# A change to a kernel

A Trainium2 kernel in raw Bass. Each change is traced through the code before it is run; then its result is given, and at the end why.

## The inputs

From the reference program:

~~~python
kernel_name = 'mk_metaformer_d1_conv_nchw512_r2_cfd832'
~~~

The reference program's inputs, by name, type and shape:

~~~text
x: float32 [128, 256, 9, 9]
L0_conv_alpha: float32 [1]
L0_conv_sa_key_w: float32 [256, 1, 3, 3]
L0_conv_sa_key_bn: float32 [4, 256]
L0_conv_sa_att_w1: float32 [256, 16, 1, 1]
L0_conv_sa_att_bn: float32 [4, 256]
L0_conv_sa_att_w2: float32 [32, 8, 1, 1]
L0_conv_sa_att_b2: float32 [32]
L0_conv_se_key_w: float32 [81, 1, 9]
L0_conv_se_key_b: float32 [81]
L0_conv_se_att_w1: float32 [81, 162]
L0_conv_se_att_bn: float32 [4, 81]
L0_conv_se_att_w2: float32 [9, 81]
L0_conv_se_att_b2: float32 [9]
L0_conv_se_val_w: float32 [256, 1, 3, 3]
L0_conv_se_val_b: float32 [256]
L0_ffn_Wr: float32 [8, 256]
L0_ffn_br: float32 [8]
L0_ffn_W1: float32 [8, 256, 512]
L0_ffn_b1: float32 [8, 512]
L0_ffn_W2: float32 [8, 512, 256]
L0_ffn_b2: float32 [8, 256]
~~~

## The kernel

This version passes the check below. Parts that the changes do not touch are left out, as marked.

~~~python
import concourse.bass as bass
from concourse import mybir
from contextlib import ExitStack
BS, C, H, W = 128, 256, 9, 9
HW = H * W
HALVES = C // 128
PIX = 3
PIX_TURNS = HW // PIX
D = 9
EXPERTS, HID = 8, 512
BN_EPS, LN_C_EPS, LN_T_EPS = 1e-5, 1e-6, 1e-5
G = 4
GROUPS = BS // G
PAIRS = GROUPS // 2
TOK = G * HW
SUBS = 3
ROWS = SUBS * 128
TURNS = BS * HW // ROWS
KB = HID // 128
QUAD = 4
QUADS = C // QUAD
DEPTH = 4
CHUNK = 32
AUX = 4624
TAP_ROWS = 64 + 11
PIECE = 512
PIECES = EXPERTS * 4
WSCALE = 64.0
SLOTS = 256
REGION = BS * HW + SLOTS
MOST = (2 * BS * HW + EXPERTS * (SLOTS - 1)) // SLOTS
TILES = MOST + MOST % 2
BAND0, BAND1 = 132, 160
ZLEN = 264
BAND1_START = 96
CREDIT = 2
CREDITED = """k1_c k1_ev tr_c xt_c xb_c v_c ks_c pt_c e_c x1_c fin_c gel_c cv_p mb_p tq_p st_v0 st_v1
              st_v2 st_v3 lg_p raw_p msk_c t_c band_p w2_p xft_c lgr_c rl_p sent0 sent1 sent2 yst0 yst1 yo_c
              back_p""".split()
def metaformer_kernel(nc, x, taps, tap_bn, tap_rows, toeplitz_mask, ident, band_masks, rot_masks, zstrings,
                      key_bias, se_w1, se_bn, se_w2, sa_w1, sa_bn, sa_w2, sa_b2, alpha, router, router_bias,
                      lower, before, region_start, turn, ffn_w, ffn_b1, ffn_b2, out):
    fp32, fp16, bf16 = mybir.dt.float32, mybir.dt.float16, mybir.dt.bfloat16
    ALU, ACT, AX = mybir.AluOpType, mybir.ActivationFunctionType, mybir.AxisListType
    ctx = ExitStack()
    with ctx:
        def sb(name, shape, dt=fp32):
            return ctx.enter_context(nc.sbuf_tensor(name, shape, dt))
        def sem(name):
            return ctx.enter_context(nc.semaphore(name))
        def dram(name, shape):
            return nc.dram_tensor(name, shape, fp32, kind="Internal").ap()
        xn_d, k1_d, v_d, ks_d = (dram(n, [BS, C * HW]) for n in ("xn_d", "k1_d", "v_d", "ks_d"))
        rows_d = dram("rows_d", [EXPERTS * REGION + SLOTS, C])
        y_d = dram("y_d", [TILES * SLOTS, C])
        u_d = dram("u_d", [HW, 128, 136])
        ident_s = sb("ident_s", [128, 128])
        band_s = sb("band_s", [128, BAND0 + BAND1])
# ... lines 59 to 73 left out
        before_s = sb("before_s", [128, 128])
        ones_s = sb("ones_s", [128, 128])
        region_s = sb("region_s", [128, EXPERTS])
        turn_s = sb("turn_s", [1, TILES])
        big = sb("big", [128, C * HW])
        pool_ = sb("pool_", [128, C * HW])
        cursor = [0]
        def take(parts, *dims):
            n = 1
            for d in dims:
                n *= d
            a = pool_[0:parts, cursor[0]:cursor[0] + n]
            cursor[0] += n
            assert cursor[0] <= C * HW
            names = "abcde"[:len(dims)]
            if len(dims) > 1:
                a = a.rearrange(f"p ({' '.join(names)}) -> p {' '.join(names)}",
                                **{m: d for m, d in zip(names, dims)})
            return a
        aux = sb("aux", [128, AUX])
        aux_at = [0]
        def take_aux(parts, *dims, dt=fp32):
            n = 1
            for d in dims:
                n *= d
            words = n if dt != fp16 else n // 2
            a = aux[0:parts, aux_at[0]:aux_at[0] + words]
            aux_at[0] += words
            assert aux_at[0] <= AUX
            a = a if dt == fp32 else a.bitcast(dt)
            names = "abcde"[:len(dims)]
            if len(dims) > 1:
                a = a.rearrange(f"p ({' '.join(names)}) -> p {' '.join(names)}",
                                **{m: d for m, d in zip(names, dims)})
            return a
# ... lines 109 to 112 left out
        kb_s = take_aux(128, HW)
        ps = ctx.enter_context(nc.psum_tensor("ps", [128, 8, 512], fp32))
# ... lines 115 to 127 left out
        aux_at[0] = 0
# ... lines 129 to 148 left out
        w_s = take(128, PIECES * PIECE).bitcast(fp16).rearrange("p (s n) -> p s n", s=2)
        b2_s = take(128, EXPERTS * C)
        stage_at = cursor[0]
        rin_s = take(128, 2, 2, C)
        yo_s = take(128, 2, 2, C)
        stage_s = pool_[:, stage_at:stage_at + 3 * PIECE].rearrange("p (a n) -> p a n", a=3)
        i32, u32 = mybir.dt.int32, mybir.dt.uint32
        pos_s = sb("pos_s", [128, TURNS * 6])
        wt_s = sb("wt_s", [128, TURNS * 6])
        idx_s = sb("idx_s", [128, SUBS, 6], u32)
        base_s = sb("base_s", [128, EXPERTS])
        til_s = sb("til_s", [128, 4, EXPERTS])
        tili_s = sb("tili_s", [128, 2, EXPERTS], i32)
        tabi_s = sb("tabi_s", [1, 2, TILES], i32)
        aux_at[0] = 0
        xf_s = take_aux(128, 3, SUBS, C)
        xs_s = [take_aux(128, HALVES, ROWS) for _ in range(2)]
        xs_at = stage_at + 3 * PIECE
        xs_s.append(pool_[:, xs_at:xs_at + HALVES * ROWS].rearrange("p (h t) -> p h t", h=HALVES))
        bs_s = take_aux(128, 3, SUBS, 10)
# ... lines 169 to 171 left out
        tot_s = take_aux(128, EXPERTS)
        at_s = take_aux(128, SUBS, EXPERTS)
        pick_s = take_aux(128, 4, 3, EXPERTS)
        aux_at[0] = 3 * SUBS * C
        tab_s = take_aux(1, 4, TILES)
        tcmp_s = take_aux(1, 2, TILES, EXPERTS)
        zero_s = take_aux(128, 2, C)
        aux_at[0] = 0
        xh_s = take_aux(128, 2, 2, HALVES * SLOTS, dt=fp16)
        hf_s = take_aux(128, KB * SLOTS)
        hh_s = take_aux(128, 2, 2, KB, SLOTS, dt=fp16)
        step_s = take_aux(128, 2, TURNS * 6)
        aux_at[0] = 0
        got_s = take_aux(128, 2, 6, C)
        mix_s = take_aux(128, SUBS, C)
        names = """tapc_c settle_g settle_v settle_p var_c root_c win_out w_in x_in0 x_in1 bn_c norm xn_out
                   k1_out0 k1_outm k1_out1 u_in0 u_in1 xp_c xb_c tr_c xt_c k1_c k1_ev tab_in mask_in tab_c xq_c rk_in0
                   rk_in1 mb_p mb_e0 mb_e1 tq_p pt_c cv_p v_c ks_c r1_c st_v0 st_v1 st_v2 st_v3 ch_d ch_g kq_in0
                   kq_in1 c_in0 c_in1 v_in0 v_in1 t_c se1_p a_c lg_p lgs_c ex_c ar_c arx_c raw_p msk_c sa1_p a2_c
                   l2_p l2m_c e_c band_p x1_c phase_a wst_in0 wst_in1 wst_in2 whi_c wlo_c b2_in rm_p rw_c xs_c
                   t1_p rl_p lgr_c var2_c ln_c rstd_c nmr_c probs_c ex2_c tot_c tri_p xft_c idx_c sent0 sent1
                   sent2 scat0 scat1 scat2 ends_c base_c pad_out tab_r rin0 rin1 tt_p xhi_c xlo_c h_p gel_c hhi_c
                   hlo_c w2_p yo_c yst0 yst1 idx2_c gat0 gat1 mx0_c mix_c back_p fin_c out_s""".split()
        S = {n: sem(n) for n in names}
        def by_pixel(buf):
            return buf[:, :].rearrange("b (c p) -> b p c", p=HW)
        x1_s = big[:, :].rearrange("p (h t) -> p h t", h=HALVES)
        W_IN = 16 * 19
        block = ctx.enter_context(nc.Block())
        @block.sync
        def _(sp):
# ... lines 203 to 206 left out
            for dst, src in ((ident_s[:, :], ident), (band_s[:, :], band_masks), (rot_s[:, :], rot_masks),
                             (alpha_s[:, 0:1], alpha), (se_w1_s[:, :, :], se_w1), (se_w2_s[:, :], se_w2),
                             (se_bn_s[:, :], se_bn), (sa_w1_s[:, :, :, :], sa_w1), (sa_w2_s[:, :, :], sa_w2),
                             (sa_bn_s[:, :, :], sa_bn), (sa_b2_s[:, :], sa_b2), (router_s[:, :, :], router),
                             (router_bias_s[:, :], router_bias), (lower_s[:, :], lower), (b1_s[:, :], ffn_b1),
                             (before_s[:, :], before),
                             (region_s[:, :], region_start), (turn_s[:, :], turn), (kb_s[:, :], key_bias)):
                sp.dma_start(dst, src).then_inc(S["w_in"], 16)
                n += 1
            assert 16 * n == W_IN
# ... lines 217 to 291 left out
            sp.dma_start(rows_d[EXPERTS * REGION:, :].rearrange("(s q) c -> q s c", q=128),
                         zero_s[:, :, :]).then_inc(S["pad_out"], 16)
            sp.wait_ge(S["pad_out"], 16 * (EXPERTS + 1))
            for k in range(3):
                sp.wait_ge(S[f"scat{k}"], 96 * (TURNS // 3))
            sp.wait_ge(S["base_c"], 1)
            sp.wait_ge(S["wlo_c"], PIECES)
            def load_rows(t, par):
                row = sp.value_load(tabi_s[0:1, 0, bass.ds(t, 1)], min_val=0, max_val=EXPERTS * REGION)
                sp.dma_start(rin_s[:, par], rows_d[bass.ds(row, SLOTS), :]
                             .rearrange("(s q) c -> q s c", q=128)).then_inc(S[f"rin{par}"], 16)
            def store_rows(t, par):
                sp.dma_start(y_d[bass.ds(t * SLOTS, SLOTS), :].rearrange("(s q) c -> q s c", q=128),
                             yo_s[:, par]).then_inc(S[f"yst{par}"], 16)
            load_rows(0, 0)
            load_rows(1, 1)
            for t in range(2):
                sp.wait_ge(S["tt_p"], t + 1)
                load_rows(t + 2, t)
            with sp.Fori(1, TILES // 2 - 1) as i:
                for par in range(2):
                    t = i * 2 + par
                    sp.wait_ge(S["tt_p"], t + 1)
                    load_rows(t + 2, par)
                    sp.wait_ge(S["yo_c"], t - 1 + CREDIT)
                    store_rows(t - 2, par)
            for t in range(TILES - 4, TILES):
                sp.wait_ge(S["yo_c"], t + 1 + CREDIT)
                store_rows(t, t % 2)
            for g in range(GROUPS):
                turns = -(-(g + 1) * TOK // ROWS)
                sp.wait_ge(S["fin_c"], turns + CREDIT)
                for h in range(HALVES):
                    sp.dma_start(out[g * G:(g + 1) * G, h * 128 * HW:(h + 1) * 128 * HW]
                                 .rearrange("b (c p) -> c b p", p=HW),
                                 x1_s[:, h, g * TOK:(g + 1) * TOK]
                                 .rearrange("c (b p) -> c b p", p=HW)).then_inc(S["out_s"], 16)
            sp.wait_ge(S["out_s"], 16 * HALVES * GROUPS)
        @block.tensor
        def _(pe):
            pe.wait_ge(S["w_in"], W_IN)
            def turn_pixels(i, par):
                pe.wait_ge(S["xp_c"], i + 1)
# ... lines 335 to 535 left out
            def up(t, par, first=False):
                e = pe.value_load(tabi_s[0:1, 1, bass.ds(t, 1)], min_val=0, max_val=EXPERTS - 1)
                pe.wait_ge(S["xlo_c"], t + 1)
                if not first:
                    pe.wait_ge(S["gel_c"], 4 * (t - 1) + CREDIT)
                pe.sem_inc(S["settle_p"], 1)
                for j in range(KB):
                    o = ps[:, 2 + 2 * par + j // 2, (j % 2) * SLOTS:(j % 2 + 1) * SLOTS]
                    n = 0
                    for k in range(HALVES):
                        for a, b in ((0, 0), (0, 1), (1, 0)):
                            last = nc.tensor.matmul(o, w_s[:, a, bass.ds(e * (4 * PIECE) + (k * HID + j * 128), 128)],
                                                    xh_s[:, par, b, k * SLOTS:(k + 1) * SLOTS],
                                                    start=n == 0, stop=n == 5)
                            n += 1
                    last.then_inc(S["h_p"], 1)
            def down(t, par):
                e = pe.value_load(tabi_s[0:1, 1, bass.ds(t, 1)], min_val=0, max_val=EXPERTS - 1)
                pe.wait_ge(S["hlo_c"], t + 1)
                pe.wait_ge(S["yo_c"], t - 1 + CREDIT)
                for s in range(2):
                    n = 0
                    for j in range(KB):
                        for a, b in ((0, 0), (0, 1), (1, 0)):
                            last = nc.tensor.matmul(ps[:, 6 + par, s * C:(s + 1) * C],
                                                    hh_s[:, par, a, j, s * 128:(s + 1) * 128],
                                                    w_s[:, b, bass.ds(e * (4 * PIECE) + (2 * PIECE + j * C), C)],
                                                    start=n == 0, stop=n == 11)
                            n += 1
                last.then_inc(S["w2_p"], 1)
# ... lines 566 to 576 left out
            up(TILES - 1, 1)
            down(TILES - 2, 0)
            down(TILES - 1, 1)
            with pe.Fori(0, TURNS) as g:
                pe.wait_ge(S["mix_c"], g + 1)
                pe.wait_ge(S["fin_c"], g + CREDIT)
                for h in range(HALVES):
                    for s in range(SUBS):
                        last = nc.tensor.transpose(ps[:, h, s * 128:(s + 1) * 128], mix_s[:, s, h * 128:(h + 1) * 128],
                                                   ident_s[0:128, 0:128])
                last.then_inc(S["back_p"], 1)
        @block.vector
        def _(dve):
            done = {"before": 0, "links": 0, "roots": 0}
            def start(ins):
                done["links"] += 1
                ins.then_inc(S["ch_d"], 1)
            def settled():
                dve.wait_ge(S["ch_d"], done["before"] + done["links"])
            def link(ins):
                start(ins)
                settled()
# ... lines 599 to 634 left out
                dve.sem_inc(S["settle_v"], 1)
# ... lines 636 to 727 left out
            def x1_rows(g):
                return x1_s[:, :, bass.ds(g * TOK, TOK)]
# ... lines 730 to 804 left out
            def low_piece(n, slot):
                dve.wait_ge(S["whi_c"], n + 1)
                cols = bass.ds(n * PIECE, PIECE)
                nc.vector.scalar_tensor_tensor(w_s[:, 1, cols], stage_s[:, slot], WSCALE, w_s[:, 0, cols],
                                               ALU.mult, ALU.subtract).then_inc(S["wlo_c"], 1)
# ... lines 810 to 814 left out
                dve.sem_inc(S["settle_v"], 1)
# ... lines 816 to 824 left out
            def router_turn(r, i, slot, ahead=True):
# ... lines 826 to 889 left out
                link(ins)
                dve.wait_ge(S[f"sent{slot}"], i + CREDIT)
                dve.sem_inc(S["settle_v"], 1)
                nc.vector.tensor_copy(idx_s[:, slot, :], pos_s[:, bass.ds(r * 6, 6)]).then_inc(S["idx_c"], 1)
            dve.wait_ge(S["t1_p"], 1)
            for s in range(SUBS):
                ins = row_part(0, s)
# ... lines 897 to 906 left out
            done["before"], done["links"] = base + per_r * (TURNS - 3), 0
            for r in range(TURNS - 3, TURNS):
                router_turn(r, r // 3, r % 3, ahead=r + 1 < TURNS)
            nc.vector.memset(zero_s[:, :, :], 0.0)
            nc.vector.tensor_copy(tili_s[:, 1, :], base_s[:, :]).then_inc(S["ends_c"], 1)
            for n in range(TURNS, PIECES):
                low_piece(n, n % 3)
            cnt, tiles, ends, delta = (til_s[:, k, :] for k in range(4))
            link(nc.vector.tensor_tensor(cnt, base_s[:, :], region_s[0:128, :], ALU.subtract))
            link(nc.vector.tensor_scalar(cnt, cnt, float(SLOTS - 1), None, ALU.add))
            link(nc.vector.tensor_copy(tili_s[:, 0, :], cnt))
# ... lines 918 to 920 left out
            link(nc.vector.tensor_copy(ends, tiles))
            for e in range(1, EXPERTS):
                link(nc.vector.tensor_tensor(ends[:, e:e + 1], ends[:, e:e + 1], ends[:, e - 1:e], ALU.add))
            link(nc.vector.tensor_tensor(delta, ends, tiles, ALU.subtract))
            link(nc.vector.scalar_tensor_tensor(delta, delta, float(SLOTS), region_s[0:128, :], ALU.mult, ALU.subtract))
            link(nc.vector.tensor_tensor(cnt[:, 1:EXPERTS], delta[:, 1:EXPERTS], delta[:, 0:EXPERTS - 1], ALU.subtract))
            full = [1, TILES, EXPERTS]
            link(nc.vector.tensor_tensor(tcmp_s[:, 0], ends[0:1, :].unsqueeze(1).to_broadcast(full),
                                         turn_s[:, :].unsqueeze(2).to_broadcast(full), ALU.is_le))
# ... lines 930 to 940 left out
            for k in range(3):
                dve.wait_ge(S[f"scat{k}"], 96 * (TURNS // 3))
            dve.wait_ge(S["pad_out"], 16 * (EXPERTS + 1))
            dve.wait_ge(S["b2_in"], 16)
            dve.sem_inc(S["tab_r"], 1)
            def split_rows(t, par):
                dve.wait_ge(S["xhi_c"], t + 1)
                nc.vector.tensor_tensor(xh_s[:, par, 1, :], ps[:, par, :], xh_s[:, par, 0, :],
                                        ALU.subtract).then_inc(S["xlo_c"], 1)
            def split_hidden(t, par):
                dve.wait_ge(S["gel_c"], 4 * (t + 1) + CREDIT)
                hi, lo = (hh_s[:, par, k].rearrange("p j n -> p (j n)") for k in range(2))
                nc.vector.tensor_copy(hi, hf_s).then_inc(S["hhi_c"], 1)
                dve.wait_ge(S["hhi_c"], t + 1)
                nc.vector.tensor_tensor(lo, hf_s, hi, ALU.subtract).then_inc(S["hlo_c"], 1)
            def scaled_rows(t, par, k):
                e = dve.value_load(tabi_s[0:1, 1, bass.ds(t, 1)], min_val=0, max_val=EXPERTS - 1)
                dve.wait_ge(S["w2_p"], t + 1 + CREDIT)
                dve.wait_ge(S[f"yst{par}"], 16 * k + CREDIT)
                nc.vector.scalar_tensor_tensor(yo_s[:, par], ps[:, 6 + par, :].rearrange("p (s c) -> p s c", s=2),
                                               1.0 / WSCALE, b2_s[:, bass.ds(e * C, C)].unsqueeze(1)
                                               .to_broadcast([128, 2, C]), ALU.mult, ALU.add).then_inc(S["yo_c"], 1)
            split_rows(0, 0)
            split_rows(1, 1)
            pos, new, other = pos_s[:, :], step_s[:, 0, :], step_s[:, 1, :]
            link(nc.vector.tensor_scalar(new, pos, delta[:, 0:1], None, ALU.add))
            for e in range(1, EXPERTS):
                link(nc.vector.tensor_scalar(other, pos, float(e * REGION), cnt[:, e:e + 1], ALU.is_ge, ALU.mult))
                link(nc.vector.tensor_tensor(new, new, other, ALU.add))
            link(nc.vector.tensor_copy(pos, new))
            with dve.Fori(0, TILES // 2 - 1) as i:
                for k in range(2):
                    t = i * 2 + 1 + k
                    split_hidden(t - 1, k)
                    dve.wait_ge(S["h_p"], 4 * t)
                    split_rows(t + 1, k)
                    scaled_rows(t - 1, k, i)
            for t in range(TILES - 2, TILES):
                split_hidden(t, t % 2)
                scaled_rows(t, t % 2, t // 2)
            def ask(g, par):
                dve.sem_inc(S["settle_v"], 1)
                nc.vector.tensor_copy(idx_s[:, par, :], pos_s[:, bass.ds(g * 6, 6)]).then_inc(S["idx2_c"], 1)
            def combine(g, par, come):
                dve.wait_ge(S[f"gat{par}"], 96 * come)
                dve.wait_ge(S["back_p"], g + CREDIT)
                dve.sem_inc(S["settle_v"], 1)
                w0, w1 = (wt_s[:, bass.ds(g * 6 + 3 * k, 3)].unsqueeze(2).to_broadcast([128, SUBS, C]) for k in range(2))
                nc.vector.tensor_tensor(mix_s[:, :, :], got_s[:, par, 0:3, :], w0, ALU.mult).then_inc(S["mx0_c"], 1)
                nc.vector.tensor_tensor(got_s[:, par, 3:6, :], got_s[:, par, 3:6, :], w1, ALU.mult).then_inc(S["mx0_c"], 1)
                dve.wait_ge(S["mx0_c"], 2 * g + 2)
                nc.vector.tensor_tensor(mix_s[:, :, :], mix_s[:, :, :], got_s[:, par, 3:6, :],
                                        ALU.add).then_inc(S["mix_c"], 1)
                dve.wait_ge(S["mix_c"], g + 1)
            def finish(g):
                x1 = x1_s[:, :, bass.ds(g * ROWS, ROWS)]
                dve.wait_ge(S["back_p"], g + 1 + CREDIT)
                nc.vector.tensor_tensor(x1, x1, ps[:, 0:2, 0:ROWS], ALU.add).then_inc(S["fin_c"], 1)
            ask(0, 0)
            ask(1, 1)
            with dve.Fori(0, TURNS // 2 - 1) as i:
                for par in range(2):
                    combine(i * 2 + par, par, i + 1)
                    ask(i * 2 + par + 2, par)
                    finish(i * 2 + par)
            for g in range(TURNS - 3, TURNS):
                combine(g, g % 2, g // 2 + 1)
                if g == TURNS - 3:
                    ask(TURNS - 1, g % 2)
                finish(g)
        @block.scalar
        def _(act):
            act.wait_ge(S["var_c"], 1)
# ... lines 1014 to 1105 left out
            def deviations(r, slot):
# ... lines 1107 to 1109 left out
                act.wait_ge(S["ln_c"], r + 1)
                nc.scalar.activation(v, v, ACT.Exp, scale=-0.5).then_inc(S["rstd_c"], 1)
            def rows(r, i, slot):
                act.wait_ge(S["nmr_c"], r + 1)
                act.wait_ge(S[f"sent{slot}"], i + CREDIT)
                for s in range(SUBS):
                    ins = nc.scalar.activation(xf_s[:, slot, s, :], ps[:, 2 * slot + s // 2, (s % 2) * C:(s % 2 + 1) * C],
                                               ACT.Identity, bias=bs_s[:, slot, s, 9:10], scale=bs_s[:, slot, s, 8:9])
                ins.then_inc(S["xft_c"], 1)
            def high_piece(n, slot, come):
                act.wait_ge(S[f"wst_in{slot}"], 16 * come)
                nc.scalar.activation(w_s[:, 0, bass.ds(n * PIECE, PIECE)], stage_s[:, slot], ACT.Copy,
                                     scale=WSCALE).then_inc(S["whi_c"], 1)
            def act_turn(r, i, slot, ahead=2):
                if ahead > 1:
# ... lines 1125 to 1143 left out
            def high_rows(t, par, first=False):
                act.wait_ge(S["tt_p"], t + 1)
                if not first:
                    act.wait_ge(S["h_p"], 4 * (t - 1))
                nc.scalar.activation(xh_s[:, par, 0, :], ps[:, par, :], ACT.Copy).then_inc(S["xhi_c"], 1)
            def gelu(t, par, first=False):
                e = act.value_load(tabi_s[0:1, 1, bass.ds(t, 1)], min_val=0, max_val=EXPERTS - 1)
                if not first:
                    act.wait_ge(S["hlo_c"], t)
                for j in range(KB):
                    act.wait_ge(S["h_p"], 4 * t + j // 2 * 2 + 2)
                    nc.scalar.activation(hf_s[:, j * SLOTS:(j + 1) * SLOTS],
                                         ps[:, 2 + 2 * par + j // 2, (j % 2) * SLOTS:(j % 2 + 1) * SLOTS], ACT.Gelu,
                                         bias=b1_s[:, bass.ds(e * KB + j, 1)], scale=1.0 / WSCALE).then_inc(S["gel_c"], 1)
            high_rows(0, 0, first=True)
            high_rows(1, 1, first=True)
# ... lines 1160 to 1163 left out
                    high_rows(t + 1, k)
                    gelu(t, 1 - k)
            gelu(TILES - 1, 1)
        @block.gpsimd
        def _(pool):
            for n in CREDITED:
                pool.sem_inc(S[n], CREDIT)
            pool.wait_ge(S["w_in"], W_IN)
            def settle():
                pool.sem_inc(S["settle_g"], 1)
            pool.wait_ge(S["tab_c"], 1)
            with pool.Fori(0, QUADS // 2) as i:
                for par in range(2):
# ... lines 1177 to 1196 left out
            def scatter(r, i, slot, relay=True):
                pool.wait_ge(S["xft_c"], r + 1 + CREDIT)
                pool.wait_ge(S["idx_c"], r + 1)
                settle()
                for k in range(6):
                    nc.gpsimd.indirect_dma_start(
                        out=rows_d[:, :], out_offset=bass.IndirectOffsetOnAxis(ap=idx_s[:, slot, k:k + 1], axis=0),
                        in_=xf_s[:, slot, k % 3, :], in_offset=None).then_inc(S[f"scat{slot}"], 16)
                if relay:
                    before, come = (slot + 2) % 3, (i + 1 if slot else i)
                    pool.wait_ge(S[f"scat{before}"], 96 * come)
                    pool.sem_inc(S[f"sent{before}"], 1)
            for r in range(3):
                scatter(r, 0, r, relay=r > 0)
            with pool.Fori(1, TURNS // 3) as i:
                for k in range(3):
                    scatter(i * 3 + k, i, k)
            for par in range(2):
                pool.wait_ge(S[f"yst{par}"], 16 * (TILES // 2) + CREDIT)
            pool.wait_ge(S["w2_p"], TILES + CREDIT)
            def gather(r, par):
                pool.wait_ge(S["idx2_c"], r + 1)
                settle()
                for k in range(6):
                    nc.gpsimd.indirect_dma_start(
                        out=got_s[:, par, k, :], out_offset=None, in_=y_d[:, :],
                        in_offset=bass.IndirectOffsetOnAxis(ap=idx_s[:, par, k:k + 1], axis=0))\
                      .then_inc(S[f"gat{par}"], 16)
            with pool.Fori(0, TURNS // 2) as i:
                for par in range(2):
                    gather(i * 2 + par, par)
            gather(TURNS - 1, 0)
def _shape_constants(np):
    toep = np.zeros((11, HW, HW + 1), np.float32)
    for ky in range(3):
        for kx in range(3):
            for y in range(H):
                for xx in range(W):
                    yy, xi = y + ky - 1, xx + kx - 1
                    if 0 <= yy < H and 0 <= xi < W:
                        toep[ky * 3 + kx, y * W + xx, yy * W + xi] = 1.0
    toep[9, :, HW] = -1.0
    toep[10, :, HW] = 1.0
    toep3 = np.zeros((TAP_ROWS, HW, HW + 1), np.float32)
    for part in range(3):
        toep3[32 * part:32 * part + 11] = toep
    toep = (toep3.view(np.uint32) >> 16).astype(np.uint16)
    r = np.arange(128)
    band0 = (abs(np.arange(BAND0)[None] - r[:, None]) <= D // 2)
    band1 = (abs(np.arange(BAND1)[None] + BAND1_START - 128 - r[:, None]) <= D // 2)
    turn = (r - D // 2) % 16
    rot = np.concatenate([(turn % 4)[:, None] == np.arange(4), (turn // 4)[:, None] == np.arange(4)], 1)
    rows = np.ones((11, 2), np.float32)
    rows[:, 1] = 0.0
    rows[10] = (0.0, 1.0)
    before = (r[:, None] < r[None]).astype(np.float32)
    region = np.tile(np.arange(EXPERTS, dtype=np.float32) * REGION, (128, 1))
    tiles = np.arange(TILES, dtype=np.float32)[None]
    lower = np.tile(np.tril(np.ones((EXPERTS, EXPERTS)), -1).reshape(1, -1), (128, 1))
    f = np.float32
    return toep, np.concatenate([band0, band1], 1).astype(f), rot.astype(f), rows, lower.astype(f), before, region, tiles
def kernel(**inputs):
    import numpy as np
    import concourse.bacc as bacc
    from concourse import mybir as mb
    from concourse.bass_utils import run_bass_kernel_spmd
    i = {k.replace("L0_", ""): np.ascontiguousarray(v) for k, v in inputs.items()}
    toep, bands, rot, rows, lower, before, region, tiles = _shape_constants(np)
    f = np.float32
    taps = np.zeros((11, 2, C), f)
    taps[0:9, 0] = i["conv_se_val_w"].reshape(C, 9).T
# ... lines 1268 to 1274 left out
    w1 = i["conv_sa_att_w1"].reshape(C, 8, 2)
# ... lines 1276 to 1284 left out
    def halves(a):
        return np.ascontiguousarray(a.reshape(HALVES, 128, -1).transpose(1, 0, 2))
# ... lines 1287 to 1289 left out
    arrays = {
# ... lines 1291 to 1295 left out
        "sa_b2": np.repeat(i["conv_sa_att_b2"], 8).reshape(HALVES, 128).T,
        "alpha": np.broadcast_to(i["conv_alpha"], (128, 1)),
        "router": halves(i["ffn_Wr"].T), "router_bias": np.broadcast_to(i["ffn_br"], (128, EXPERTS)),
        "lower": lower, "before": before, "region_start": region, "turn": tiles,
        "ffn_w": np.concatenate([w1p, w2p], 1).reshape(PIECES, 128, PIECE),
        "ffn_b1": i["ffn_b1"].reshape(EXPERTS * KB, 128).T,
        "ffn_b2": i["ffn_b2"],
# ... lines 1303 to 1305 left out
    for name, a in arrays.items():
        a = np.ascontiguousarray(a)
        feeds[f"in_{name}"] = a
        args.append(nc.dram_tensor(f"in_{name}", a.shape, mb.dt.from_np(a.dtype), kind="ExternalInput").ap())
    args.append(nc.dram_tensor("out_0", (BS, C * HW), mb.dt.float32, kind="ExternalOutput").ap())
# ... lines 1311 to 1314 left out
~~~

## The check

Each version is built for the chip and then run in the instruction-level simulator with its race detector on. The run must end, and the outputs must be finite and agree with the reference within bounds. A version can fail by a data race, a semaphore race, a deadlock, NaN or inf, wrong values, a read of memory that it has not written, or a refusal by the build. The simulator fills memory that was never written with NaN and refuses most reads of bytes that still belong to an earlier tile. The race detector takes semaphore waits and drains, with what follows from them, as order. Queue order serves between TensorE's matmuls and transposes, except in the row-tile case below; on another engine it does not order a compute instruction's write after an earlier compute instruction's read, whatever the distance. It also counts as data races, when nothing orders them, two engines on one PSUM bank and 32-partition quadrant, reads included; two matmuls from different row tiles of one tiling mode into one bank and quadrant; and two Pool instructions in which different Q7 cores both read or both write the same 16 partitions, the cores being counted from each operand's start partition. A wait on an engine's compute instruction covers its earlier compute instructions. Most reads of SBUF or PSUM bytes last written under another tensor's name are refused, padding included.

## Change 1, to the kernel above

~~~diff
--- before.py
+++ after.py
@@ -3,6 +3,7 @@
 from contextlib import ExitStack
 BS, C, H, W = 128, 256, 9, 9
 HW = H * W
+TOKENS = BS * HW
 HALVES = C // 128
 PIX = 3
 PIX_TURNS = HW // PIX
@@ -21,10 +22,11 @@
 QUADS = C // QUAD
 DEPTH = 4
 CHUNK = 32
-AUX = 4624
+AUX = 4640
 TAP_ROWS = 64 + 11
 PIECE = 512
 PIECES = EXPERTS * 4
+WIDE = C + 2
 WSCALE = 64.0
 SLOTS = 256
 REGION = BS * HW + SLOTS
@@ -35,11 +37,11 @@
 BAND1_START = 96
 CREDIT = 2
 CREDITED = """k1_c k1_ev tr_c xt_c xb_c v_c ks_c pt_c e_c x1_c fin_c gel_c cv_p mb_p tq_p st_v0 st_v1
-              st_v2 st_v3 lg_p raw_p msk_c t_c band_p w2_p xft_c lgr_c rl_p sent0 sent1 sent2 yst0 yst1 yo_c
-              back_p""".split()
+              st_v2 st_v3 lg_p raw_p msk_c t_c band_p w2_p xft_c lgr_c rl_p sent0 sent1 sent2 yo_c
+              back_p tag_c idx2_c""".split()
 def metaformer_kernel(nc, x, taps, tap_bn, tap_rows, toeplitz_mask, ident, band_masks, rot_masks, zstrings,
                       key_bias, se_w1, se_bn, se_w2, sa_w1, sa_bn, sa_w2, sa_b2, alpha, router, router_bias,
-                      lower, before, region_start, turn, ffn_w, ffn_b1, ffn_b2, out):
+                      lower, before, region_start, turn, token, ffn_w, ffn_b1, ffn_b2, out):
     fp32, fp16, bf16 = mybir.dt.float32, mybir.dt.float16, mybir.dt.bfloat16
     ALU, ACT, AX = mybir.AluOpType, mybir.ActivationFunctionType, mybir.AxisListType
     ctx = ExitStack()
@@ -51,8 +53,8 @@
         def dram(name, shape):
             return nc.dram_tensor(name, shape, fp32, kind="Internal").ap()
         xn_d, k1_d, v_d, ks_d = (dram(n, [BS, C * HW]) for n in ("xn_d", "k1_d", "v_d", "ks_d"))
-        rows_d = dram("rows_d", [EXPERTS * REGION + SLOTS, C])
-        y_d = dram("y_d", [TILES * SLOTS, C])
+        rows_d = dram("rows_d", [EXPERTS * REGION + SLOTS, WIDE])
+        y_d = dram("y_d", [2 * TOKENS + SLOTS, C])
         u_d = dram("u_d", [HW, 128, 136])
         ident_s = sb("ident_s", [128, 128])
         band_s = sb("band_s", [128, BAND0 + BAND1])
@@ -74,6 +76,8 @@
         before_s = sb("before_s", [128, 128])
         ones_s = sb("ones_s", [128, 128])
         region_s = sb("region_s", [128, EXPERTS])
+        beyond_s = sb("beyond_s", [128, EXPERTS])
+        token_s = sb("token_s", [128, TURNS * SUBS + 2])
         turn_s = sb("turn_s", [1, TILES])
         big = sb("big", [128, C * HW])
         pool_ = sb("pool_", [128, C * HW])
@@ -149,7 +153,7 @@
         w_s = take(128, PIECES * PIECE).bitcast(fp16).rearrange("p (s n) -> p s n", s=2)
         b2_s = take(128, EXPERTS * C)
         stage_at = cursor[0]
-        rin_s = take(128, 2, 2, C)
+        rin_s = take(128, 2, 2, WIDE)
         yo_s = take(128, 2, 2, C)
         stage_s = pool_[:, stage_at:stage_at + 3 * PIECE].rearrange("p (a n) -> p a n", a=3)
         i32, u32 = mybir.dt.int32, mybir.dt.uint32
@@ -157,11 +161,14 @@
         wt_s = sb("wt_s", [128, TURNS * 6])
         idx_s = sb("idx_s", [128, SUBS, 6], u32)
         base_s = sb("base_s", [128, EXPERTS])
+        tag_s = sb("tag_s", [128, 2, 2, 2])
+        to_s = sb("to_s", [128, 2, 2], u32)
+        here_s = sb("here_s", [128, 2, 2])
         til_s = sb("til_s", [128, 4, EXPERTS])
         tili_s = sb("tili_s", [128, 2, EXPERTS], i32)
         tabi_s = sb("tabi_s", [1, 2, TILES], i32)
         aux_at[0] = 0
-        xf_s = take_aux(128, 3, SUBS, C)
+        xf_s = take_aux(128, 3, SUBS, WIDE)
         xs_s = [take_aux(128, HALVES, ROWS) for _ in range(2)]
         xs_at = stage_at + 3 * PIECE
         xs_s.append(pool_[:, xs_at:xs_at + HALVES * ROWS].rearrange("p (h t) -> p h t", h=HALVES))
@@ -172,18 +179,17 @@
         tot_s = take_aux(128, EXPERTS)
         at_s = take_aux(128, SUBS, EXPERTS)
         pick_s = take_aux(128, 4, 3, EXPERTS)
-        aux_at[0] = 3 * SUBS * C
+        aux_at[0] = 3 * SUBS * WIDE
         tab_s = take_aux(1, 4, TILES)
         tcmp_s = take_aux(1, 2, TILES, EXPERTS)
-        zero_s = take_aux(128, 2, C)
+        zero_s = take_aux(128, 2, WIDE)
         aux_at[0] = 0
         xh_s = take_aux(128, 2, 2, HALVES * SLOTS, dt=fp16)
         hf_s = take_aux(128, KB * SLOTS)
         hh_s = take_aux(128, 2, 2, KB, SLOTS, dt=fp16)
-        step_s = take_aux(128, 2, TURNS * 6)
         aux_at[0] = 0
         got_s = take_aux(128, 2, 6, C)
-        mix_s = take_aux(128, SUBS, C)
+        mix_s = take_aux(128, 2, SUBS, C)
         names = """tapc_c settle_g settle_v settle_p var_c root_c win_out w_in x_in0 x_in1 bn_c norm xn_out
                    k1_out0 k1_outm k1_out1 u_in0 u_in1 xp_c xb_c tr_c xt_c k1_c k1_ev tab_in mask_in tab_c xq_c rk_in0
                    rk_in1 mb_p mb_e0 mb_e1 tq_p pt_c cv_p v_c ks_c r1_c st_v0 st_v1 st_v2 st_v3 ch_d ch_g kq_in0
@@ -191,12 +197,12 @@
                    l2_p l2m_c e_c band_p x1_c phase_a wst_in0 wst_in1 wst_in2 whi_c wlo_c b2_in rm_p rw_c xs_c
                    t1_p rl_p lgr_c var2_c ln_c rstd_c nmr_c probs_c ex2_c tot_c tri_p xft_c idx_c sent0 sent1
                    sent2 scat0 scat1 scat2 ends_c base_c pad_out tab_r rin0 rin1 tt_p xhi_c xlo_c h_p gel_c hhi_c
-                   hlo_c w2_p yo_c yst0 yst1 idx2_c gat0 gat1 mx0_c mix_c back_p fin_c out_s""".split()
+                   hlo_c w2_p yo_c tag_c idx2_c yst0 yst1 gat0 gat1 mx0_c mix_c back_p fin_c out_s meta_c settle_s""".split()
         S = {n: sem(n) for n in names}
         def by_pixel(buf):
             return buf[:, :].rearrange("b (c p) -> b p c", p=HW)
         x1_s = big[:, :].rearrange("p (h t) -> p h t", h=HALVES)
-        W_IN = 16 * 19
+        W_IN = 16 * 20
         block = ctx.enter_context(nc.Block())
         @block.sync
         def _(sp):
@@ -210,7 +216,7 @@
                              (sa_bn_s[:, :, :], sa_bn), (sa_b2_s[:, :], sa_b2), (router_s[:, :, :], router),
                              (router_bias_s[:, :], router_bias), (lower_s[:, :], lower), (b1_s[:, :], ffn_b1),
                              (before_s[:, :], before),
-                             (region_s[:, :], region_start), (turn_s[:, :], turn), (kb_s[:, :], key_bias)):
+                             (region_s[:, :], region_start), (turn_s[:, :], turn), (token_s[:, :], token), (kb_s[:, :], key_bias)):
                 sp.dma_start(dst, src).then_inc(S["w_in"], 16)
                 n += 1
             assert 16 * n == W_IN
@@ -300,32 +306,45 @@
                 row = sp.value_load(tabi_s[0:1, 0, bass.ds(t, 1)], min_val=0, max_val=EXPERTS * REGION)
                 sp.dma_start(rin_s[:, par], rows_d[bass.ds(row, SLOTS), :]
                              .rearrange("(s q) c -> q s c", q=128)).then_inc(S[f"rin{par}"], 16)
-            def store_rows(t, par):
-                sp.dma_start(y_d[bass.ds(t * SLOTS, SLOTS), :].rearrange("(s q) c -> q s c", q=128),
-                             yo_s[:, par]).then_inc(S[f"yst{par}"], 16)
             load_rows(0, 0)
             load_rows(1, 1)
             for t in range(2):
                 sp.wait_ge(S["tt_p"], t + 1)
+                sp.wait_ge(S["tag_c"], t + 1 + CREDIT)
                 load_rows(t + 2, t)
             with sp.Fori(1, TILES // 2 - 1) as i:
                 for par in range(2):
                     t = i * 2 + par
                     sp.wait_ge(S["tt_p"], t + 1)
+                    sp.sem_inc(S["settle_s"], 1)
+                    sp.wait_ge(S["tag_c"], t + 1 + CREDIT)
                     load_rows(t + 2, par)
-                    sp.wait_ge(S["yo_c"], t - 1 + CREDIT)
-                    store_rows(t - 2, par)
-            for t in range(TILES - 4, TILES):
-                sp.wait_ge(S["yo_c"], t + 1 + CREDIT)
-                store_rows(t, t % 2)
-            for g in range(GROUPS):
-                turns = -(-(g + 1) * TOK // ROWS)
-                sp.wait_ge(S["fin_c"], turns + CREDIT)
+            for par in range(2):
+                sp.wait_ge(S[f"yst{par}"], 32 * (TILES // 2))
+            sp.wait_ge(S["w2_p"], TILES + CREDIT)
+            def load_results(r, par):
+                if r >= 2:
+                    sp.wait_ge(S["mix_c"], r - 1)
+                for k in range(2):
+                    at = k * TOKENS + r * ROWS
+                    sp.dma_start(got_s[:, par, k * SUBS:(k + 1) * SUBS, :],
+                                 y_d[at:at + ROWS, :].rearrange("(s q) c -> q s c", q=128)).then_inc(S[f"gat{par}"], 16)
+            def store_group(g):
+                sp.wait_ge(S["fin_c"], -(-(g + 1) * TOK // ROWS) + CREDIT)
                 for h in range(HALVES):
                     sp.dma_start(out[g * G:(g + 1) * G, h * 128 * HW:(h + 1) * 128 * HW]
                                  .rearrange("b (c p) -> c b p", p=HW),
                                  x1_s[:, h, g * TOK:(g + 1) * TOK]
                                  .rearrange("c (b p) -> c b p", p=HW)).then_inc(S["out_s"], 16)
+            g = 0
+            for r in range(TURNS):
+                load_results(r, r % 2)
+                while g < GROUPS and -(-(g + 1) * TOK // ROWS) <= r - 2:
+                    store_group(g)
+                    g += 1
+            while g < GROUPS:
+                store_group(g)
+                g += 1
             sp.wait_ge(S["out_s"], 16 * HALVES * GROUPS)
         @block.tensor
         def _(pe):
@@ -577,14 +596,18 @@
             up(TILES - 1, 1)
             down(TILES - 2, 0)
             down(TILES - 1, 1)
-            with pe.Fori(0, TURNS) as g:
-                pe.wait_ge(S["mix_c"], g + 1)
-                pe.wait_ge(S["fin_c"], g + CREDIT)
+            def back(r, par):
+                pe.wait_ge(S["mix_c"], r + 1)
+                pe.wait_ge(S["fin_c"], r - 1 + CREDIT)
                 for h in range(HALVES):
                     for s in range(SUBS):
-                        last = nc.tensor.transpose(ps[:, h, s * 128:(s + 1) * 128], mix_s[:, s, h * 128:(h + 1) * 128],
-                                                   ident_s[0:128, 0:128])
+                        last = nc.tensor.transpose(ps[:, 2 * par + h, s * 128:(s + 1) * 128],
+                                                   mix_s[:, par, s, h * 128:(h + 1) * 128], ident_s[:, :])
                 last.then_inc(S["back_p"], 1)
+            with pe.Fori(0, TURNS // 2) as i:
+                for par in range(2):
+                    back(i * 2 + par, par)
+            back(TURNS - 1, 0)
         @block.vector
         def _(dve):
             done = {"before": 0, "links": 0, "roots": 0}
@@ -890,6 +913,7 @@
                 link(ins)
                 dve.wait_ge(S[f"sent{slot}"], i + CREDIT)
                 dve.sem_inc(S["settle_v"], 1)
+                nc.vector.tensor_copy(xf_s[:, slot, :, C:C + 1], pos_s[:, bass.ds(r * 6, SUBS)].unsqueeze(2))
                 nc.vector.tensor_copy(idx_s[:, slot, :], pos_s[:, bass.ds(r * 6, 6)]).then_inc(S["idx_c"], 1)
             dve.wait_ge(S["t1_p"], 1)
             for s in range(SUBS):
@@ -907,11 +931,14 @@
             done["before"], done["links"] = base + per_r * (TURNS - 3), 0
             for r in range(TURNS - 3, TURNS):
                 router_turn(r, r // 3, r % 3, ahead=r + 1 < TURNS)
-            nc.vector.memset(zero_s[:, :, :], 0.0)
+            nc.vector.tensor_scalar(beyond_s[:, :], region_s[:, :], float(REGION), None, ALU.add)
+            link(nc.vector.memset(zero_s[:, :, :], 0.0))
+            nc.vector.memset(zero_s[:, :, C:C + 1], -1.0)
+            nc.vector.tensor_copy(zero_s[:, :, C + 1:WIDE], token_s[:, TURNS * SUBS:].unsqueeze(2))
             nc.vector.tensor_copy(tili_s[:, 1, :], base_s[:, :]).then_inc(S["ends_c"], 1)
             for n in range(TURNS, PIECES):
                 low_piece(n, n % 3)
-            cnt, tiles, ends, delta = (til_s[:, k, :] for k in range(4))
+            cnt, tiles, ends = (til_s[:, k, :] for k in range(3))
             link(nc.vector.tensor_tensor(cnt, base_s[:, :], region_s[0:128, :], ALU.subtract))
             link(nc.vector.tensor_scalar(cnt, cnt, float(SLOTS - 1), None, ALU.add))
             link(nc.vector.tensor_copy(tili_s[:, 0, :], cnt))
@@ -921,9 +948,6 @@
             link(nc.vector.tensor_copy(ends, tiles))
             for e in range(1, EXPERTS):
                 link(nc.vector.tensor_tensor(ends[:, e:e + 1], ends[:, e:e + 1], ends[:, e - 1:e], ALU.add))
-            link(nc.vector.tensor_tensor(delta, ends, tiles, ALU.subtract))
-            link(nc.vector.scalar_tensor_tensor(delta, delta, float(SLOTS), region_s[0:128, :], ALU.mult, ALU.subtract))
-            link(nc.vector.tensor_tensor(cnt[:, 1:EXPERTS], delta[:, 1:EXPERTS], delta[:, 0:EXPERTS - 1], ALU.subtract))
             full = [1, TILES, EXPERTS]
             link(nc.vector.tensor_tensor(tcmp_s[:, 0], ends[0:1, :].unsqueeze(1).to_broadcast(full),
                                          turn_s[:, :].unsqueeze(2).to_broadcast(full), ALU.is_le))
@@ -947,6 +971,23 @@
                 dve.wait_ge(S["xhi_c"], t + 1)
                 nc.vector.tensor_tensor(xh_s[:, par, 1, :], ps[:, par, :], xh_s[:, par, 0, :],
                                         ALU.subtract).then_inc(S["xlo_c"], 1)
+            def tags(t, par):
+                dve.wait_ge(S["idx2_c"], t - 1 + CREDIT)
+                dve.sem_inc(S["settle_v"], 1)
+                nc.vector.tensor_copy(tag_s[:, par], rin_s[:, par, :, C:WIDE]).then_inc(S["tag_c"], 1)
+            def destinations(t, par, e):
+                pos, first = tag_s[:, par, :, 0], tag_s[:, par, :, 1]
+                dve.wait_ge(S["tag_c"], t + 1 + CREDIT)
+                dve.sem_inc(S["settle_v"], 1)
+                nc.vector.tensor_scalar(here_s[:, 0], pos, region_s[:, bass.ds(e, 1)], None, ALU.is_ge).then_inc(S["meta_c"], 1)
+                dve.wait_ge(S["meta_c"], 2 * t + 1)
+                dve.sem_inc(S["settle_v"], 1)
+                nc.vector.scalar_tensor_tensor(here_s[:, 1], pos, beyond_s[:, bass.ds(e, 1)], here_s[:, 0],
+                                               ALU.is_lt, ALU.mult).then_inc(S["meta_c"], 1)
+                dve.wait_ge(S["meta_c"], 2 * t + 2)
+                dve.sem_inc(S["settle_v"], 1)
+                nc.vector.scalar_tensor_tensor(to_s[:, par], here_s[:, 1], -float(TOKENS), first,
+                                               ALU.mult, ALU.add).then_inc(S["idx2_c"], 1)
             def split_hidden(t, par):
                 dve.wait_ge(S["gel_c"], 4 * (t + 1) + CREDIT)
                 hi, lo = (hh_s[:, par, k].rearrange("p j n -> p (j n)") for k in range(2))
@@ -955,59 +996,50 @@
                 nc.vector.tensor_tensor(lo, hf_s, hi, ALU.subtract).then_inc(S["hlo_c"], 1)
             def scaled_rows(t, par, k):
                 e = dve.value_load(tabi_s[0:1, 1, bass.ds(t, 1)], min_val=0, max_val=EXPERTS - 1)
+                destinations(t, par, e)
+                if not isinstance(k, int) or k:
+                    dve.wait_ge(S[f"yst{par}"], 32 * k)
                 dve.wait_ge(S["w2_p"], t + 1 + CREDIT)
-                dve.wait_ge(S[f"yst{par}"], 16 * k + CREDIT)
                 nc.vector.scalar_tensor_tensor(yo_s[:, par], ps[:, 6 + par, :].rearrange("p (s c) -> p s c", s=2),
                                                1.0 / WSCALE, b2_s[:, bass.ds(e * C, C)].unsqueeze(1)
                                                .to_broadcast([128, 2, C]), ALU.mult, ALU.add).then_inc(S["yo_c"], 1)
             split_rows(0, 0)
             split_rows(1, 1)
-            pos, new, other = pos_s[:, :], step_s[:, 0, :], step_s[:, 1, :]
-            link(nc.vector.tensor_scalar(new, pos, delta[:, 0:1], None, ALU.add))
-            for e in range(1, EXPERTS):
-                link(nc.vector.tensor_scalar(other, pos, float(e * REGION), cnt[:, e:e + 1], ALU.is_ge, ALU.mult))
-                link(nc.vector.tensor_tensor(new, new, other, ALU.add))
-            link(nc.vector.tensor_copy(pos, new))
-            with dve.Fori(0, TILES // 2 - 1) as i:
+            tags(0, 0)
+            tags(1, 1)
+            def dve_tile(t, k, i):
+                split_hidden(t - 1, k)
+                dve.wait_ge(S["h_p"], 4 * t)
+                split_rows(t + 1, k)
+                scaled_rows(t - 1, k, i)
+                tags(t + 1, k)
+            for k in range(2):
+                dve_tile(1 + k, k, 0)
+            with dve.Fori(1, TILES // 2 - 1) as i:
                 for k in range(2):
-                    t = i * 2 + 1 + k
-                    split_hidden(t - 1, k)
-                    dve.wait_ge(S["h_p"], 4 * t)
-                    split_rows(t + 1, k)
-                    scaled_rows(t - 1, k, i)
+                    dve_tile(i * 2 + 1 + k, k, i)
             for t in range(TILES - 2, TILES):
                 split_hidden(t, t % 2)
                 scaled_rows(t, t % 2, t // 2)
-            def ask(g, par):
+            def combine(r, par):
+                dve.wait_ge(S["mx0_c"], r + 1)
+                dve.wait_ge(S["back_p"], r - 1 + CREDIT)
                 dve.sem_inc(S["settle_v"], 1)
-                nc.vector.tensor_copy(idx_s[:, par, :], pos_s[:, bass.ds(g * 6, 6)]).then_inc(S["idx2_c"], 1)
-            def combine(g, par, come):
-                dve.wait_ge(S[f"gat{par}"], 96 * come)
-                dve.wait_ge(S["back_p"], g + CREDIT)
-                dve.sem_inc(S["settle_v"], 1)
-                w0, w1 = (wt_s[:, bass.ds(g * 6 + 3 * k, 3)].unsqueeze(2).to_broadcast([128, SUBS, C]) for k in range(2))
-                nc.vector.tensor_tensor(mix_s[:, :, :], got_s[:, par, 0:3, :], w0, ALU.mult).then_inc(S["mx0_c"], 1)
-                nc.vector.tensor_tensor(got_s[:, par, 3:6, :], got_s[:, par, 3:6, :], w1, ALU.mult).then_inc(S["mx0_c"], 1)
-                dve.wait_ge(S["mx0_c"], 2 * g + 2)
-                nc.vector.tensor_tensor(mix_s[:, :, :], mix_s[:, :, :], got_s[:, par, 3:6, :],
-                                        ALU.add).then_inc(S["mix_c"], 1)
-                dve.wait_ge(S["mix_c"], g + 1)
-            def finish(g):
-                x1 = x1_s[:, :, bass.ds(g * ROWS, ROWS)]
-                dve.wait_ge(S["back_p"], g + 1 + CREDIT)
-                nc.vector.tensor_tensor(x1, x1, ps[:, 0:2, 0:ROWS], ALU.add).then_inc(S["fin_c"], 1)
-            ask(0, 0)
-            ask(1, 1)
-            with dve.Fori(0, TURNS // 2 - 1) as i:
+                for s in range(SUBS):
+                    ins = nc.vector.scalar_tensor_tensor(mix_s[:, par, s, :], got_s[:, par, SUBS + s, :],
+                                                         wt_s[:, bass.ds(r * 6 + (3 + s), 1)], got_s[:, par, s, :],
+                                                         ALU.mult, ALU.add)
+                ins.then_inc(S["mix_c"], 1)
+            def finish(r, par):
+                x1 = x1_s[:, :, bass.ds(r * ROWS, ROWS)]
+                dve.wait_ge(S["back_p"], r + 1 + CREDIT)
+                nc.vector.tensor_tensor(x1, x1, ps[:, 2 * par:2 * par + 2, 0:ROWS], ALU.add).then_inc(S["fin_c"], 1)
+            combine(0, 0)
+            with dve.Fori(0, TURNS // 2) as i:
                 for par in range(2):
-                    combine(i * 2 + par, par, i + 1)
-                    ask(i * 2 + par + 2, par)
-                    finish(i * 2 + par)
-            for g in range(TURNS - 3, TURNS):
-                combine(g, g % 2, g // 2 + 1)
-                if g == TURNS - 3:
-                    ask(TURNS - 1, g % 2)
-                finish(g)
+                    combine(i * 2 + par + 1, 1 - par)
+                    finish(i * 2 + par, par)
+            finish(TURNS - 1, 0)
         @block.scalar
         def _(act):
             act.wait_ge(S["var_c"], 1)
@@ -1113,9 +1145,10 @@
                 act.wait_ge(S["nmr_c"], r + 1)
                 act.wait_ge(S[f"sent{slot}"], i + CREDIT)
                 for s in range(SUBS):
-                    ins = nc.scalar.activation(xf_s[:, slot, s, :], ps[:, 2 * slot + s // 2, (s % 2) * C:(s % 2 + 1) * C],
-                                               ACT.Identity, bias=bs_s[:, slot, s, 9:10], scale=bs_s[:, slot, s, 8:9])
-                ins.then_inc(S["xft_c"], 1)
+                    nc.scalar.activation(xf_s[:, slot, s, 0:C], ps[:, 2 * slot + s // 2, (s % 2) * C:(s % 2 + 1) * C],
+                                         ACT.Identity, bias=bs_s[:, slot, s, 9:10], scale=bs_s[:, slot, s, 8:9])
+                nc.scalar.activation(xf_s[:, slot, :, C + 1:WIDE], token_s[:, bass.ds(r * SUBS, SUBS)].unsqueeze(2),
+                                     ACT.Copy).then_inc(S["xft_c"], 1)
             def high_piece(n, slot, come):
                 act.wait_ge(S[f"wst_in{slot}"], 16 * come)
                 nc.scalar.activation(w_s[:, 0, bass.ds(n * PIECE, PIECE)], stage_s[:, slot], ACT.Copy,
@@ -1164,6 +1197,16 @@
                     high_rows(t + 1, k)
                     gelu(t, 1 - k)
             gelu(TILES - 1, 1)
+            def weigh(r, par, come):
+                act.wait_ge(S[f"gat{par}"], 32 * come)
+                for s in range(SUBS):
+                    ins = nc.scalar.activation(got_s[:, par, s, :], got_s[:, par, s, :], ACT.Copy,
+                                               scale=wt_s[:, bass.ds(r * 6 + s, 1)])
+                ins.then_inc(S["mx0_c"], 1)
+            with act.Fori(0, TURNS // 2) as i:
+                for par in range(2):
+                    weigh(i * 2 + par, par, i + 1)
+            weigh(TURNS - 1, 0, TURNS // 2 + 1)
         @block.gpsimd
         def _(pool):
             for n in CREDITED:
@@ -1211,21 +1254,17 @@
             with pool.Fori(1, TURNS // 3) as i:
                 for k in range(3):
                     scatter(i * 3 + k, i, k)
-            for par in range(2):
-                pool.wait_ge(S[f"yst{par}"], 16 * (TILES // 2) + CREDIT)
-            pool.wait_ge(S["w2_p"], TILES + CREDIT)
-            def gather(r, par):
-                pool.wait_ge(S["idx2_c"], r + 1)
+            def return_rows(t, par):
+                pool.wait_ge(S["idx2_c"], t + 1 + CREDIT)
+                pool.wait_ge(S["yo_c"], t + 1 + CREDIT)
                 settle()
-                for k in range(6):
+                for k in range(2):
                     nc.gpsimd.indirect_dma_start(
-                        out=got_s[:, par, k, :], out_offset=None, in_=y_d[:, :],
-                        in_offset=bass.IndirectOffsetOnAxis(ap=idx_s[:, par, k:k + 1], axis=0))\
-                      .then_inc(S[f"gat{par}"], 16)
-            with pool.Fori(0, TURNS // 2) as i:
+                        out=y_d[:, :], out_offset=bass.IndirectOffsetOnAxis(ap=to_s[:, par, k:k + 1], axis=0),
+                        in_=yo_s[:, par, k, :], in_offset=None).then_inc(S[f"yst{par}"], 16)
+            with pool.Fori(0, TILES // 2) as i:
                 for par in range(2):
-                    gather(i * 2 + par, par)
-            gather(TURNS - 1, 0)
+                    return_rows(i * 2 + par, par)
 def _shape_constants(np):
     toep = np.zeros((11, HW, HW + 1), np.float32)
     for ky in range(3):
@@ -1252,16 +1291,17 @@
     before = (r[:, None] < r[None]).astype(np.float32)
     region = np.tile(np.arange(EXPERTS, dtype=np.float32) * REGION, (128, 1))
     tiles = np.arange(TILES, dtype=np.float32)[None]
+    token = TOKENS + np.arange(TOKENS + SLOTS, dtype=np.float32).reshape(-1, 128).T
     lower = np.tile(np.tril(np.ones((EXPERTS, EXPERTS)), -1).reshape(1, -1), (128, 1))
     f = np.float32
-    return toep, np.concatenate([band0, band1], 1).astype(f), rot.astype(f), rows, lower.astype(f), before, region, tiles
+    return toep, np.concatenate([band0, band1], 1).astype(f), rot.astype(f), rows, lower.astype(f), before, region, tiles, token
 def kernel(**inputs):
     import numpy as np
     import concourse.bacc as bacc
     from concourse import mybir as mb
     from concourse.bass_utils import run_bass_kernel_spmd
     i = {k.replace("L0_", ""): np.ascontiguousarray(v) for k, v in inputs.items()}
-    toep, bands, rot, rows, lower, before, region, tiles = _shape_constants(np)
+    toep, bands, rot, rows, lower, before, region, tiles, token = _shape_constants(np)
     f = np.float32
     taps = np.zeros((11, 2, C), f)
     taps[0:9, 0] = i["conv_se_val_w"].reshape(C, 9).T
@@ -1296,7 +1336,7 @@
         "sa_b2": np.repeat(i["conv_sa_att_b2"], 8).reshape(HALVES, 128).T,
         "alpha": np.broadcast_to(i["conv_alpha"], (128, 1)),
         "router": halves(i["ffn_Wr"].T), "router_bias": np.broadcast_to(i["ffn_br"], (128, EXPERTS)),
-        "lower": lower, "before": before, "region_start": region, "turn": tiles,
+        "lower": lower, "before": before, "region_start": region, "turn": tiles, "token": token,
         "ffn_w": np.concatenate([w1p, w2p], 1).reshape(PIECES, 128, PIECE),
         "ffn_b1": i["ffn_b1"].reshape(EXPERTS * KB, 128).T,
         "ffn_b2": i["ffn_b2"],
~~~

### Trace

**1. Hunks in order.**
- Constants: `TOKENS` = 10368, `AUX` 4624 to 4640 words, `WIDE` = 258. `yst0`, `yst1` leave `CREDITED`; `tag_c`, `idx2_c` join it.
- DRAM: `rows_d` rows become 258 wide, and `y_d` becomes [20992, 256].
- SBUF: `beyond_s`, `token_s` [128, 83], `tag_s`, `to_s` (u32, two parities), `here_s`; `rin_s`, `xf_s`, `zero_s` widened; `step_s` removed; `mix_s` doubled.
- Semaphores `tag_c`, `meta_c` and `settle_s` are new; `W_IN` becomes 16*20.
- SP: `store_rows` removed; `load_rows` also waits `tag_c`; `load_results` and `store_group` added.
- PE: `back` alternates banks 0-1 and 2-3.
- DVE: column C of `xf_s`, tags on `zero_s`, delta arithmetic removed, `tags` and `destinations` added, new `combine` and `finish`.
- ACT: token column, `weigh`. Pool: `return_rows` scatters into `y_d` and replaces `gather`.
- Host: the `token` array.

**2. Space and shapes.** TURNS = 27, TILES = 88. The table overlay of aux is 2322 + 352 + 1408 + 516 = 4598 words, and got plus mix is 3072 + 1536 = 4608; both fit 4640. The router overlay has left-out parts, so its total cannot be formed. In `pool_`, 16384 + 2048 + 1032 + 1024 = 20488 fits 20736. The host's `token` is 10624 values reshaped to (83, 128) and transposed, which matches `token_s`. The list of loads gains one entry, so 20 * 16 = `W_IN`.

**3. Tag values.** A routed row carries its first-choice position in column 256 and `TOKENS + n` in column 257. `destinations` computes 1 when the position lies in the region of expert e, else 0, and then `here * -TOKENS + first`. A first choice goes to n and a second to 10368 + n. A pad row holds -1 and 20736 + j, so it goes to rows 20736..20991, inside `y_d`. `load_results` reads n and `TOKENS` + n, which agrees.

**4. Who writes `xf_s` before the scatter?** ACT writes columns 0:256 and 257 and then increments `xft_c`. DVE writes column 256 after `dve.wait_ge(S[f"sent{slot}"], i + CREDIT)` and before the copy that increments `idx_c`. `scatter` waits both counts, and a wait on an engine's compute instruction covers its earlier compute instructions. This closes.

**5. `tag_s` and `rin_s` reuse.** `tags(t+1, k)` overwrites what `destinations(t-1)` read; its wait is `idx2_c >= t + 2`, exactly the count after tile t-1 with CREDIT. `load_rows(t+2)` overwrites `rin_s[par]` after `tag_c >= t + 3`, the count after `tags(t)`. For the first read of `rin_s`, `tags(0,0)` follows `split_rows(0,0)`, whose `xhi_c` chain runs through `tt_p`; the PE wait on `rin` is in left-out lines.

**6. `here_s` reuse.** The second op of tile t+1 overwrites `here_s[:, 1]`, read by the third op of tile t. In the loop, `tags` between them waits `idx2_c` for tile t. At the tail, tiles 86 and 87 have no `tags` between, but `split_hidden(87)` contains `dve.wait_ge(S["hhi_c"], t + 1)` on a DVE instruction issued after the read. This closes too.

**7. `yo_s` and the `yst` counts.** Each tile adds 2 * 16 = 32. For tile t = 2k + par, the wait `32 * k` means all earlier tiles of that parity. With k = 0 it is skipped; tile 2 waits 32; tile 86 waits 32 * 43. Tile t's own increments come only after its `yo_c`, so no other increment meets the count. `yo_s` itself is guarded.

**8. `to_s` reuse.** Does the same wait guard the index tile? The order in `scaled_rows` is:

`destinations(t, par, e)`
`if not isinstance(k, int) or k: dve.wait_ge(S[f"yst{par}"], 32 * k)`

The last instruction of `destinations` writes `to_s[:, par]`. Pool reads those bytes in `return_rows(t-2, par)`, through `IndirectOffsetOnAxis(ap=to_s[:, par, k:k + 1], axis=0)`. The write therefore precedes the wait that would show tile t-2's scatters finished.

By hand: `dve_tile(1, 0, 0)` writes `to_s[:, 0]` for tile 0, then `yo_s[:, 0]`, and raises `yo_c`. `dve_tile(2, 1, 0)` does the same for tile 1. Both have k = 0, so DVE has waited on no `yst` at all. Then the loop with i = 1, k = 0 calls `scaled_rows(2, 0, 1)`, and its `destinations` rewrites `to_s[:, 0]`; only afterwards comes `yst0 >= 32`.

Could another wait order it? Before the write, DVE waits `gel_c`, `hhi_c`, `h_p`, `xhi_c`, `tag_c`, `idx2_c`, `meta_c` and, for earlier tiles, `w2_p`. The printed increments of these come from ACT, PE or DVE, apart from Pool's starting credits. None is raised by `return_rows`. SP waits `yst` only after all loads have been issued. So nothing connects Pool's read for tile 0 to DVE's write for tile 2.

In a middle trip, tile 40 writes `to_s[:, 0]` when DVE's last `yst0` wait was 32 * 19, at tile 38, which covers tile 36 but not tile 38. The `yst1` wait of tile 39 covers tile 37. The scatter of tile 38 remains uncovered. At the tail, tile 86 has the same gap towards tile 84.

Does `dve.sem_inc(S["settle_v"], 1)` help? It can at most settle DVE itself; it does not wait for Pool. The DMA page of the Trainium skill gives the completion semaphore as the ordering an author has, and that wait comes too late here. The finding is a write-after-read race on `to_s`.

**9. Pad rows of `y_d`.** Neighbouring tiles with pads both write rows from 20736 on, for instance unused tiles at the end, and `return_rows(t)` is ordered only after tile t-2. These would be unordered writes of unread rows, a second place of the same class if the detector goes by rows.

**10. The last phase.** SP waits both `yst` at 32 * 44 and `w2_p` before loading `got_s`. The reuse of `got_s[par]` waits `mix_c >= r - 1`, i.e. `combine(r-2)`. `combine(r)` waits `back_p` for turn r-2, and `back(r)` waits `fin_c` for turn r-2, which matches the doubled `mix_s` and banks. `combine(r+1)` before `finish(r)` needs no later event, so there is no cycle. `store_group` asks only for turns up to r-2 while loads proceed. This phase closes.

**11. Weighing.** Counts, shapes and values agree, and no cycle appears. The `to_s` rewrite from tile 2 on has no order against Pool's index read two tiles earlier, on every schedule. The pad-row overlap is of the same kind and less certain. The forecast is a data race, first met on `to_s`.

Verdict before the run: it fails with a data race (chance of passing: 8 in 100).

### Result

The version failed with a data race.

~~~text
RaceCondition: Single-core race (core 0)
WRITE(to_s) without proper synchronization with prior op READ(to_s) that updates yst0 to 16, but this WRITE only waited on yst0 >= 0.
Prior Instruction I-6052 :  PL DMACopy out=[dt.float32@y_d_set:[[256, 20992], [1, 256]]] in=[dt.float32@pool__set+19464:[[20736, 128], [1, 256]], dt.uint32@to_s_set:[[4, 128], [1, 1]], R[Pool_last_index_6050]] queue=qPoolDynamic mode=Copy oob_is_err=True cce_op=AluOpType.bypass single_packet=False ant_dge_precooked=False  update:S[yst0]+=16
Current Instruction I-4637 : DVE TensorScalarPtr out=[dt.uint32@to_s_set:[[4, 128], [1, 2]]] in=[dt.float32@here_s_set+2:[[4, 128], [1, 2]], -10368, dt.float32@tag_s_set+1:[[8, 128], [2, 2]]] op0=AluOpType.mult reverse0=False op1=AluOpType.add reverse1=False apply_transpose=False is_tensor_scalar_addr=False is_scalar_tensor_tensor=True is_tensor_tensor_scan=False negate_second_output=False  update:S[idx2_c]++1
~~~

## Trying a fix

Step 8 found this fault: the prior READ(to_s) is Pool's indirect DMA for tile 0, raising `yst0` to 16; the current DVE write, with -10368 and `idx2_c`, is tile 2's last line of `destinations`, issued before `yst0 >= 32`. Step 9's pad rows, 20736 onward, lack a completion wait between neighbouring tiles.

~~~diff
--- before.py
+++ after.py
@@ -997,7 +997,7 @@
             def scaled_rows(t, par, k):
                 e = dve.value_load(tabi_s[0:1, 1, bass.ds(t, 1)], min_val=0, max_val=EXPERTS - 1)
-                destinations(t, par, e)
                 if not isinstance(k, int) or k:
                     dve.wait_ge(S[f"yst{par}"], 32 * k)
+                destinations(t, par, e)
                 dve.wait_ge(S["w2_p"], t + 1 + CREDIT)
                 nc.vector.scalar_tensor_tensor(yo_s[:, par], ps[:, 6 + par, :].rearrange("p (s c) -> p s c", s=2),
@@ -1255,5 +1255,5 @@
                 for k in range(3):
                     scatter(i * 3 + k, i, k)
-            def return_rows(t, par):
+            def return_rows(t, par, come):
                 pool.wait_ge(S["idx2_c"], t + 1 + CREDIT)
                 pool.wait_ge(S["yo_c"], t + 1 + CREDIT)
@@ -1263,7 +1263,8 @@
                         out=y_d[:, :], out_offset=bass.IndirectOffsetOnAxis(ap=to_s[:, par, k:k + 1], axis=0),
                         in_=yo_s[:, par, k, :], in_offset=None).then_inc(S[f"yst{par}"], 16)
+                pool.wait_ge(S[f"yst{par}"], 32 * come)
             with pool.Fori(0, TILES // 2) as i:
                 for par in range(2):
-                    return_rows(i * 2 + par, par)
+                    return_rows(i * 2 + par, par, i + 1)
 def _shape_constants(np):
     toep = np.zeros((11, HW, HW + 1), np.float32)
~~~

Tile t's index write now follows both scatters of tile t-2, and Pool issues a tile only after the preceding tile's rows have landed, so neither `to_s` nor the pad rows race. Counts stay at 32 per tile, ending at 32 * 44. No cycle arises, since each wait asks only for scatters whose `idx2_c` and `yo_c` are already raised. The main risk is a hidden fault in the rewritten combine phase or in left-out lines. Chance of passing: 77 in 100.

The patched version passed the check.

The run confirms that the patched version passes the check; it was not run on a chip. With the wait moved, the patch cures the race on `to_s`. Pool's new wait orders more than that fault needs: tiles without pad rows also lose the overlap of their scatters with the next tile's. No run tested either hunk alone, so the need for Pool's wait is unproven. The printed code shows no further place to mend.

## Why change 1 failed

The deciding rule is in the stated check: waits and drains, with what follows from them, give order, so a write after another engine's read needs a wait that covers the read.

In the earlier kernel `ask` rewrote the indices of a gather only after `combine` had waited on `gat`; its first two calls, which overwrite scatter indices, stood behind the `scat` waits.

A chip could be harmed too (not run). The skill calls unsynchronised access to the same memory by two engines a real hazard, and a late Pool would send rows to another tile's destinations.

The trace in hindsight. The trace's forecast was right, and step 8 decided it: the write "precedes the wait that would show tile t-2's scatters finished". The message settles its first case, the one between tiles 0 and 2.

For step 9, the printed code shows that neighbouring tiles' scatters are unordered and that a pad row goes to row 20736 or beyond; which tiles hold pad rows rests partly on left-out lines, and no run shows that the detector reports the overlap. The patched version orders those writes as well, so its pass leaves that question open.

Step 5 left the `rin` wait, and step 2 the router overlay, to left-out lines.

To carry over. When another engine rewrites a buffer from which a DMA takes its indices, check that the write of the new indices is ordered after that DMA's completion, by a wait on it or an explicit drain that covers it, or by what follows from one. Such a wait that stands only before the write of the data it sends comes too late.
